# A change to a kernel

A Trainium2 kernel in raw Bass. Each change is traced through the code before it is run; then its result is given, and at the end why.

## The inputs

From the reference program:

~~~python
kernel_name = 'mk_vit_tower_d1_tok_img256_03ee64'
~~~

The reference program's inputs, by name, type and shape:

~~~text
x: float32 [4, 256, 56, 56]
L0_tok_w1: float32 [768, 256]
L0_tok_b1: float32 [768]
L0_tok_w2: float32 [256, 256]
L0_tok_b2: float32 [256]
L0_tok_pos_emb: float32 [7, 7]
L0_attn_qkv_w: float32 [256, 768]
L0_attn_qkv_b: float32 [768]
L0_attn_proj_w: float32 [256, 256]
L0_attn_proj_b: float32 [256]
L0_attn_rpb_table: float32 [127, 8]
L0_ffn_attention_mask: float32 [8, 1, 1, 4096]
L0_ffn_wr: float32 [256, 1]
L0_ffn_br: float32 [1]
L0_ffn_w1: float32 [256, 1024]
L0_ffn_b1: float32 [1024]
L0_ffn_w2: float32 [1024, 256]
L0_ffn_b2: float32 [256]
~~~

## The kernel

This version passes the check below. Parts that the changes do not touch are left out, as marked.

~~~python
from contextlib import ExitStack
import concourse.bass as bass
from concourse import mybir
ALU = mybir.AluOpType
ACT = mybir.ActivationFunctionType
AX = mybir.AxisListType
F32 = mybir.dt.float32
F32R = mybir.dt.float32r
B = 4
C = 256
CT = C // 128
SIDE = 56
N = SIDE * SIDE
NH = 8
DH = C // NH
# ... lines 16 to 18 left out
UNITS = B * N // UNIT
HALFROW = SIDE // 2
CH = 448
CHUNKS = B * N // CH
PER_IMAGE = N // CH
QT = 112
NQ = CH // QT
G = 2
HG = NH // G
FIRST = 64
KT = 1 + (N - FIRST) // 128
SLOTS = 5
STACK = 3 * DH
HID = 4 * C
HT = HID // 128
KEEP = max(1, N // 2) - 1
# ... lines 35 to 37 left out
def view(dram, offset, dims):
    return bass.AP(dram.tensor, offset, dims)
ONE = 1
def start_counts(nc, sems, more=None):
    with nc.Block() as block:
        @block.vector
        def _(dve):
# ... lines 45 to 48 left out
def setup_tables(nc, d):
    with ExitStack() as ctx:
        sb = lambda n, s, t=F32: ctx.enter_context(nc.sbuf_tensor(n, s, t))
        sem = lambda n: ctx.enter_context(nc.semaphore(n))
# ... lines 53 to 66 left out
        def _(sp):
# ... lines 68 to 82 left out
            for v in (1, 3):
                for off in (half * GROUP, half):
                    for part in (0, 28):
                        sp.dma_start(table(v, off + part * GROUP, [[GROUP, 28], [1, 28]]), d.negs).then_inc(masked, 16)
                        sp.dma_start(table(v, off + part * GROUP + 28, [[GROUP, 28], [1, 28]]),
# ... lines 88 to 98 left out
        def _(act):
# ... lines 100 to 108 left out
            for g in range(G):
                act.dma_start(d.corner[g, :, 0], corner_hi[:, g * HG:(g + 1) * HG, :].bitcast(F32)).then_inc(corner_out, 16)
                act.dma_start(d.corner[g, :, 1], corner_lo[:, g * HG:(g + 1) * HG, :].bitcast(F32)).then_inc(corner_out, 16)
            act.wait_ge(corner_out, 16 * 2 * G)
        @block.vector
        def _(dve):
# ... lines 115 to 125 left out
def window_attention(nc, d):
    with ExitStack() as ctx:
# ... lines 128 to 130 left out
        def sem(name):
            sems.append(ctx.enter_context(nc.semaphore(name)))
            return sems[-1]
# ... lines 134 to 137 left out
        ones = sb("ones", [GROUP, DH])
# ... lines 139 to 166 left out
        SCALE = 1.0 / float(DH) ** 0.5
        @block.sync
        def _(sp):
# ... lines 170 to 178 left out
            def pair(m, last_row):
# ... lines 180 to 189 left out
            def body(m, last_row, more):
                pair(m, last_row)
# ... lines 192 to 196 left out
            rows = UNITS // B // 2
            with sp.Fori(0, B - 1) as b:
                with sp.Fori(0, rows - 1) as r:
                    body(b * rows + r, 0, True)
                body(b * rows + rows - 1, 1, True)
            with sp.Fori(0, rows - 1) as r:
                body((B - 1) * rows + r, 0, True)
            body(B * rows - 1, 1, False)
# ... lines 205 to 207 left out
        def _(pool):
# ... lines 209 to 222 left out
        def _(pe):
# ... lines 224 to 244 left out
            def scores(n, u, half):
# ... lines 246 to 248 left out
                for c in range(CT):
                    for j in range(4):
                        rows = slice(32 * j, 32 * j + 32)
                        q = qk[u][rows, c, half * GROUP:(half + 1) * GROUP]
                        kk = qk[u][rows, CT + c, half * GROUP:(half + 1) * GROUP]
# ... lines 254 to 263 left out
            def weigh(n, u, half):
# ... lines 265 to 267 left out
                for c in range(CT):
                    for j in range(4):
                        nc.tensor.matmul(ps_t[32 * j:32 * j + 32, 0, c * GROUP:(c + 1) * GROUP],
                                         v[u][:, half, (4 * c + j) * DH:(4 * c + j + 1) * DH],
# ... lines 272 to 277 left out
            def unit(n, u, more):
                scores(n, u, 1)
# ... lines 280 to 289 left out
                if more:
                    scores(n + 1, 1 - u, 0)
# ... lines 292 to 295 left out
            scores(0, 0, 0)
# ... lines 297 to 302 left out
        def _(dve):
# ... lines 304 to 352 left out
        def _(act):
# ... lines 354 to 393 left out
def project_qkv(nc, d):
    with ExitStack() as ctx:
# ... lines 396 to 398 left out
        def sem(name):
            sems.append(ctx.enter_context(nc.semaphore(name)))
            return sems[-1]
# ... lines 402 to 416 left out
        xnT = sb("xnT", [128, CT, CH])
        full = [sb(f"full{i}", [128, CH]) for i in range(2)]
        hi = [sb(f"hi{i}", [128, CH], F32R) for i in range(2)]
        lo = [sb(f"lo{i}", [128, CH], F32R) for i in range(2)]
# ... lines 421 to 438 left out
        SCALE = float(DH) ** -0.5
        @block.sync
        def _(sp):
# ... lines 442 to 450 left out
            def stores(m):
                sp.wait_ge(h_kept, ONE + 2 * m + 2)
                sp.dma_start(d.h1[m], h1[:, :, :]).then_inc(h_out, 16)
                for job in range(QK):
                    sp.wait_ge(hi_ready, ONE + QK * m + job + 1)
                    sp.dma_start((d.q, d.k)[job // CT][job % CT, 0][:, bass.ds(m * CH, CH)], hi[job % 2][:, :].bitcast(F32)).then_inc(parts_out[job % 2], 16)
                    sp.wait_ge(lo_ready, ONE + QK * m + job + 1)
                    sp.dma_start((d.q, d.k)[job // CT][job % CT, 1][:, bass.ds(m * CH, CH)], lo[job % 2][:, :].bitcast(F32)).then_inc(parts_out[job % 2], 16)
# ... lines 459 to 475 left out
        def _(pool):
# ... lines 477 to 498 left out
        def _(pe):
# ... lines 500 to 519 left out
            def project(m):
                pe.wait_ge(xT_kept, ONE + CT * (m + 1))
                for job in range(QK):
                    pe.wait_ge(full_ready, ONE + QK * m + job - job % 2)
                    for c in range(CT):
                        mm = nc.tensor.matmul(ps_q[:, job % 2, 0:CH], w[:, c, job * 128:(job + 1) * 128],
# ... lines 526 to 547 left out
        def _(dve):
# ... lines 549 to 552 left out
                    dve.wait_ge(h_ready, ONE + 2 * m + a + 1)
                    nc.vector.tensor_tensor(h1[:, 2 * a:2 * a + 2, :].rearrange("p r c -> p (r c)"), ps_h[0:QT, a, :],
                                            bias_out[:, 0:2, :].rearrange("p r c -> p (r c)"),
                                            ALU.add).then_inc(h_kept, 1)
                dve.wait_ge(h_kept, ONE + 2 * m + 2)
                for r in range(NQ):
                    nc.vector.bn_stats(stats[:, r, :], h1[:, r, :]).then_inc(stats_ready, 1)
                dve.wait_ge(stats_ready, ONE + NQ * (m + 1))
                nc.vector.tensor_tensor(both[:, :, :], stats[:, :, 1:3], stats[:, :, 4:6], ALU.add).then_inc(mv_ready, 1)
                nc.vector.tensor_tensor(apart[:, :], stats[:, :, 1], stats[:, :, 4], ALU.subtract).then_inc(mv_ready, 1)
                dve.wait_ge(mv_ready, ONE + 5 * m + 2)
                nc.vector.tensor_scalar(mean[:, :], both[:, :, 0], 0.5, None, ALU.mult).then_inc(mv_ready, 1)
                nc.vector.tensor_scalar(within[:, :], both[:, :, 1], 1.0 / C, EPS, ALU.mult,
                                        ALU.add).then_inc(mv_ready, 1)
                nc.vector.scalar_tensor_tensor(out=between[:, :], in0=apart[:, :], scalar=0.25, in1=apart[:, :],
                                               op0=ALU.mult, op1=ALU.mult).then_inc(mv_ready, 1)
                dve.wait_ge(mv_ready, ONE + 5 * (m + 1))
                nc.vector.tensor_tensor(veps[:, :], within[:, :], between[:, :], ALU.add).then_inc(veps_ready, 1)
                dve.wait_ge(rstd_ready, ONE + m + 1)
                dve.wait_ge(xT_ready, ONE + CT * m)
                for r in range(NQ):
                    nc.vector.tensor_scalar(xn[:, r, :], h1[:, r, :], mean[:, r:r + 1], rstd[:, r:r + 1],
                                            ALU.subtract, ALU.mult).then_inc(xn_ready, 1)
            def high(m):
                for job in range(QK):
                    dve.wait_ge(full_ready, ONE + QK * m + job + 1)
                    dve.wait_ge(lo_ready, ONE + QK * m + job - job % 2)
                    dve.wait_ge(parts_out[job % 2], ONE + 32 * (QK // 2 * m + job // 2))
                    nc.vector.tensor_copy(hi[job % 2][:, :], full[job % 2][:, :]).then_inc(hi_ready, 1)
            def keep_v(m):
                dve.wait_ge(v_out, ONE + 16 * m)
                for a in range(2):
                    dve.wait_ge(v_ready, ONE + 2 * m + a + 1)
                    nc.vector.tensor_tensor(v[:, 2 * a:2 * a + 2, :].rearrange("p r c -> p (r c)"), ps_v[0:QT, a, :],
                                            bias_v[:, 0:2, :].rearrange("p r c -> p (r c)"),
                                            ALU.add).then_inc(v_kept, 1)
            nc.vector.tensor_scalar(bias_col[:, 0:CT], bias_col[:, 0:CT], SCALE, None, ALU.mult).then_inc(bias_set, 1)
            norm(0)
            with dve.Fori(0, CHUNKS - 1) as m:
                norm(m + 1)
                high(m)
                keep_v(m)
            high(CHUNKS - 1)
            keep_v(CHUNKS - 1)
        @block.scalar
        def _(act):
            def keep_xT(m):
                act.wait_ge(v_ready, ONE + 2 * m)
                for c in range(CT):
                    act.wait_ge(xT_ready, ONE + CT * m + c + 1)
                    nc.scalar.activation(xnT[:, c, :], ps_x[:, c, 0:CH], ACT.Copy).then_inc(xT_kept, 1)
            def keep(m):
                for job in range(QK):
                    act.wait_ge(q_ready, ONE + QK * m + job + 1)
                    act.wait_ge(lo_ready, ONE + QK * m + job - job % 2)
                    nc.scalar.activation(full[job % 2][:, :], ps_q[:, job % 2, 0:CH], ACT.Identity,
                                         bias=bias_col[:, job:job + 1],
                                         scale=SCALE if job < CT else 1.0).then_inc(full_ready, 1)
            act.wait_ge(bias_set, ONE + 1)
            keep_xT(0)
            with act.Fori(0, CHUNKS - 1) as m:
                keep(m)
                keep_xT(m + 1)
            keep(CHUNKS - 1)
BLK = 128
AHEAD = 5 * BLK
PHASES = B * G
# ... lines 620 to 627 stand in the diff
    for s, blocks in enumerate(GROUP_BLOCKS):
        entries += [("max", s, blocks[0], j, c) for j in range(HG) for c in range(PER_IMAGE)]
        for p in range(2):
            entries += [("max", s, r, j, c) for r in blocks[1:] for j in (2 * p, 2 * p + 1) for c in range(PER_IMAGE)]
            entries.append(("turn", s, p))
    for e in [e for e in entries if e[0] == "turn"]:
        at = entries.index(e)
        entries.remove(e)
        entries.insert(min(len(entries), at + TURN_AFTER), e)
    maxes, need = 0, [MAX_EACH * (blocks[-1] + 1) + spill for blocks, spill in zip(GROUP_BLOCKS, SPILLS)]
    need[-1] -= SPILLS[-1]
    for n, e in enumerate(entries):
        maxes += e[0] == "max"
        if maxes == need[len(ends)] and (n + 1 == len(entries) or entries[n + 1][0] == "max"):
            ends.append(n + 1)
    begins = [SPILLS[-1]] + ends[:-1]
    slots = [[(e, 0) for e in range(a, z)] for a, z in zip(begins, ends)]
    slots[-1] += [(e, 1) for e in range(SPILLS[-1])]
    return entries, slots
def full_attention(nc, d):
    with ExitStack() as ctx:
        sb = lambda n, s, t=F32: ctx.enter_context(nc.sbuf_tensor(n, s, t))
        ps = lambda n, s: ctx.enter_context(nc.psum_tensor(n, s, F32))
        sems = []
        def sem(name):
            sems.append(ctx.enter_context(nc.semaphore(name)))
            return sems[-1]
        keys = [sb(f"keys{u}", [STACK + 1, HG, N], F32R) for u in range(2)]
        queries = [sb(f"queries{u}", [STACK + 1, HG, AHEAD], F32R) for u in range(2)]
        values = [sb(f"values{u}", [128, KT, HG * DH]) for u in range(2)]
        corner_hi = sb("corner_hi3", [128, HG, BLK], F32R)
        corner_lo = sb("corner_lo3", [128, HG, BLK], F32R)
        prob = sb("prob3", [128, SLOTS, HG, CH])
        tile_sum = [sb(f"tile_sum{i}", [128, HG, CH]) for i in range(2)]
        ident = sb("ident3", [128, 128])
        ident_r = sb("ident_r", [128, 128], F32R)
        ones = sb("ones3", [128, 2, DH])
        tops = sb("tops", [BLK, HG, 4, PER_IMAGE])
        shift = sb("shift", [BLK, 2, KT, 2])
# ... lines 667 to 674 stand in the diff
        ps_d = ps("ps_d", [128, 512])
        s_ready, exp_done, tile_used, d_used, summed = (
            sem("s_ready3"), sem("exp_done"), sem("tile_used"), sem("d_used"), sem("summed"))
        m_ready, m_used, shift_ready = sem("m_ready"), sem("m_used"), sem("shift_ready")
# ... lines 679 to 685 stand in the diff
        out_out = [sem(f"out_out{u}") for u in range(2)]
        HALVES = PER_IMAGE * PHASES
        TILES = HG * KT
        SUMS = len(SUM_TILES)
        D_ITEMS = SUMS + 1
        BEHIND = SLOTS - 1
        RECIPS = 8
        NORMALIZE_AT = 21
# ... lines 694 to 700 stand in the diff
        block = ctx.enter_context(nc.Block())
        class Half:
            def __init__(self, n, k):
                q, r = divmod(k, ROUND)
                self.h = n * ROUND + k
                self.hm = r
                self.s = r % PER_IMAGE
                self.g = r // PER_IMAGE
                self.b = n + q
                self.p = n * G + (G * q + self.g)
                self.u = self.g
                self.v = r % 2
                self.has_before = not (n is FIRST_ROUND and k == 0)
                self.has_next = not (n is FIRST_ROUND and k == HALVES - 1)
        FIRST_ROUND = 0
        def halves(engine, half):
            half(Half(FIRST_ROUND, 0))
            with engine.Fori(0, B - 1) as n:
                for k in range(1, ROUND + 1):
                    half(Half(n, k))
            for k in range((B - 1) * ROUND + 1, B * ROUND):
                half(Half(FIRST_ROUND, k))
        def after(x):
            n = Half(FIRST_ROUND, x.hm + 1)
            n.h = x.h + 1
            wraps = x.s == PER_IMAGE - 1
            n.p = x.p + int(wraps)
            n.b = x.b + int(wraps and x.g == 1)
            return n
        def last_phase(x):
            return isinstance(x.h, int) and x.h >= HALVES - PER_IMAGE
        def score_bank(hm, i):
            return (i + hm) % SB
        def bank_before(hm, i):
            if i >= SB:
                return i - SB + 1
            before = (hm - 1) % ROUND
            return max(k for k in range(TILES) if score_bank(before, k) == score_bank(hm, i)) + 1 - TILES
        def keys_of(t):
# ... lines 740 to 745 stand in the diff
                if t in tiles:
                    return n + max(1, tiles.index(t))
                n += adds
        @block.sync
        def _(sp):
            def load_keys(x, j):
                for row, part in ((0, 0), (DH, 1), (2 * DH, 0)):
                    sp.dma_start(keys[x.u][row:row + DH, j, :].bitcast(F32),
                                 d.k[x.g, part, j * DH:(j + 1) * DH, bass.ds(x.b * N, N)]).then_inc(k_in[x.u][j], 16)
            def load_values(x):
                cols = slice(x.g * HG * DH, (x.g + 1) * HG * DH)
                sp.dma_start(values[x.u][0:FIRST, 0, :], d.v_rows[x.b, 0:FIRST, cols]).then_inc(v_in[x.u], 16)
                sp.dma_start(values[x.u][:, 1:KT, :],
                             d.v_rows[x.b, FIRST:N, cols].rearrange("(t p) c -> p t c", p=128)).then_inc(v_in[x.u], 16)
# ... lines 760 to 769 stand in the diff
                                 d.q[x.g, part, :, bass.ds(x.b * N, BLK)].rearrange("(j d) n -> d j n", j=HG)
                                 ).then_inc(ahead_in, 16)
            def load_corner(x):
                sp.dma_start(corner_hi[:, :, :].bitcast(F32), d.corner[x.g, :, 0]).then_inc(corner_in, 16)
                sp.dma_start(corner_lo[:, :, :].bitcast(F32), d.corner[x.g, :, 1]).then_inc(corner_in, 16)
            def shifts(x, p):
                sp.wait_ge(m_used, ONE + ENTRIES * x.p + entry_of_turn(x.s, p) + 1)
                for j in range(2):
                    sp.dma_start(queries[x.v][STACK:STACK + 1, 2 * p + j, 0:4 * BLK].bitcast(F32),
                                 shift_rows[p][j:8:2, :].bitcast(F32)).then_inc(shift_in[p], 16)
            def store(x):
                sp.wait_ge(out_ready, ONE + x.h + 1)
                sp.dma_start(d.a2[G * PER_IMAGE * x.b + G * x.s + x.g], out[x.v][:, :]).then_inc(out_out[x.v], 16)
            def half(x):
                y = after(x)
                if x.has_next:
                    sp.wait_ge(s_ready, ONE + TILES * x.h)
                    load_queries(y)
                    if y.s == PER_IMAGE - 1 and not last_phase(y):
                        load_ahead(after(y))
                    more = not last_phase(x)
                    if more and x.s < HG:
                        load_keys(phase_after(x), x.s)
                    if more and x.s == 1:
                        load_corner(phase_after(x))
                    if more and x.s == HG:
                        load_values(phase_after(x))
                    shifts(y, 0)
                if x.has_before:
                    store(half_before(x))
                if x.has_next:
                    shifts(y, 1)
            def phase_after(x):
                y = Half(FIRST_ROUND, (x.hm // PER_IMAGE + 1) * PER_IMAGE)
                y.p, y.b = x.p + 1, x.b + x.g
                return y
            def half_before(x):
                y = Half(FIRST_ROUND, (x.hm - 1) % ROUND)
                y.h = x.h - 1
                y.b = x.b - int(x.hm == 0)
                return y
            first = Half(FIRST_ROUND, 0)
            load_queries(first)
            for j in range(HG):
                load_keys(first, j)
            load_corner(first)
            load_values(first)
            for p in range(2):
                shifts(first, p)
            halves(sp, half)
            store(Half(FIRST_ROUND, HALVES - 1))
            for u in range(2):
                sp.wait_ge(out_out[u], ONE + 8 * HALVES)
        @block.gpsimd
        def _(pool):
            nc.gpsimd.memset(ident[:, :], 0.0).then_inc(id_zero, 1)
            pool.wait_ge(id_zero, ONE + 1)
            nc.gpsimd.affine_select(out=ident[:, :], in_=ident[:, :], compare_op=ALU.not_equal, fill=1.0, base=0,
                                    pattern=[[-1, 128]], channel_multiplier=1).then_inc(id_set, 1)
            pool.wait_ge(id_set, ONE + 1)
            nc.gpsimd.tensor_copy(ident_r[:, :], ident[:, :]).then_inc(idr_set, 1)
            pool.wait_ge(idr_set, ONE + 1)
            nc.gpsimd.memset(ones[:, 1, :], 1.0).then_inc(rows_set, 1)
            for u in range(2):
                pool.wait_ge(rows_set, ONE + u + 1)
                nc.gpsimd.memset(keys[u][STACK:STACK + 1, :, :].bitcast(F32), 1.0).then_inc(rows_set, 1)
            def normalize(h, v):
                pool.wait_ge(recip_done, ONE + RECIPS * (h + 1))
                nc.gpsimd.tensor_tensor(out[v][:, :], out[v][:, :], den[:, :], ALU.mult).then_inc(out_ready, 1)
            def half(x):
                n = 0
                for k, tiles in enumerate(SUM_TILES):
                    if x.has_before or k > 1:
                        pool.wait_ge(d_used, ONE + x.h * D_ITEMS + (k if k > 1 else k - 1))
                    for before, t in zip(tiles, tiles[1:]):
                        pool.wait_ge(exp_done, ONE + x.h * TILES + HG * (t + 1))
                        left = prob[:, before % SLOTS, :, :]
                        if before != tiles[0]:
                            pool.wait_ge(summed, ONE + x.h * ADDS_HALF + n)
                            left = tile_sum[k % 2][:, :, :]
                        nc.gpsimd.tensor_tensor(tile_sum[k % 2][:, :, :], left, prob[:, t % SLOTS, :, :],
                                                ALU.add).then_inc(summed, 1)
                        n += 1
                        if t == NORMALIZE_AT and x.has_before:
                            normalize(x.h - 1, 1 - x.v)
            half(Half(FIRST_ROUND, 0))
            half(Half(FIRST_ROUND, 1))
            with pool.Fori(1, HALVES // 2) as h:
                for v in range(2):
                    x = Half(FIRST_ROUND, 2 + v)
                    x.h = 2 * h + v
                    half(x)
            normalize(HALVES - 1, (HALVES - 1) % 2)
        @block.tensor
        def _(pe):
            pe.wait_ge(idr_set, ONE + 1)
            def score(x, t, j):
                at, k = keys_of(t)
                i = HG * t + j
                if t == 0 and j % 2 == 0:
                    pe.wait_ge(shift_in[j // 2], ONE + 32 * (x.h + 1))
                if x.has_before or i >= SB:
                    pe.wait_ge(exp_done, ONE + x.h * TILES + bank_before(x.hm, i))
                o = ps_s[0:k, score_bank(x.hm, i), :]
                last = t == KT - 1 and x.s == 0
                own = (CH * x.s) % BLK
                mm = nc.tensor.matmul(o[:, 0:CH], keys[x.u][:, j, at:at + k], queries[x.v][:, j, own:own + CH],
                                      start=True, stop=not last, skip_group_check=last)
                if last:
                    for part in (corner_hi, corner_lo):
                        mm = nc.tensor.matmul(o[:, 0:BLK], ident_r[:, :], part[:, j, :],
                                              start=False, stop=part is corner_lo, skip_group_check=True)
                mm.then_inc(s_ready, 1)
            def weigh(x, t):
                pe.wait_ge(exp_done, ONE + x.h * TILES + HG * (t + 1))
                if t == 0:
                    pe.wait_ge(o_kept, ONE + x.h)
                    if x.s == 0:
                        pe.wait_ge(v_in[x.u], ONE + 32 * (x.b + 1))
                for j in range(HG):
                    mm = nc.tensor.matmul(ps_o[j * DH:(j + 1) * DH, 0:CH], values[x.u][:, t, j * DH:(j + 1) * DH],
                                          prob[:, t % SLOTS, j, :], start=(t == 0), stop=(t == KT - 1))
                mm.then_inc(tile_used, 1)
            def total(x, k):
                if k == 0:
                    pe.wait_ge(den_kept, ONE + x.h)
                else:
                    pe.wait_ge(summed, ONE + x.h * ADDS_HALF + sum(ADDS[:k]))
                for j in range(HG):
                    moving = prob[:, 0, j, :] if k == 0 else tile_sum[(k - 1) % 2][:, j, :]
                    mm = nc.tensor.matmul(ps_d[j * DH:(j + 1) * DH, 0:CH], ones[:, int(k > 0), :], moving,
                                          start=(k == 0), stop=(k == SUMS))
# ... lines 902 to 935 stand in the diff
                    mm = nc.tensor.matmul(o[:, CH - BLK:CH], corner_hi[:, j, :], ident_r[:, :],
                                          start=False, stop=True, skip_group_check=True)
                mm.then_inc(m_ready, 1)
            bursts = {i: [] for i in range(TILES)}
            for t in range(0, KT, 2):
                i = HG * min(t + 2, KT) + 3
                bursts[i % TILES] += [(weigh, k, i >= TILES) for k in range(t, min(t + 2, KT))]
            bursts[HG * 4 + 3].append((total, 0, False))
            for k, tiles in enumerate(SUM_TILES):
                i = HG * tiles[-1] + 15
                while not bursts[i % TILES]:
                    i += 1
                bursts[i % TILES].append((total, k + 1, i >= TILES))
            for i in bursts:
                bursts[i].sort(key=lambda item: not item[2])
            def half(x):
                y = after(x)
                slot = [(e, n) for e, n in slots[y.s] if not (n and last_phase(y))] if x.has_next else []
                done = 0
                for i in range(TILES):
                    score(x, i // HG, i % HG)
                    while done < len(slot) and (done + 1) * TILES <= (i + 1) * len(slot):
                        fill(y, *slot[done])
                        done += 1
                    for what, k, of_before in bursts[i]:
                        if not of_before:
                            what(x, k)
                        elif x.has_before:
                            what(before(x), k)
            def before(x):
                y = Half(FIRST_ROUND, (x.hm - 1) % ROUND)
                y.h = x.h - 1
                return y
            for e in range(slots[0][-1][0] + 1):
                fill(Half(FIRST_ROUND, 0), e, 0)
            pe.wait_ge(ones_set, ONE + 5)
            pe.wait_ge(rows_set, ONE + 3)
            halves(pe, half)
            end = Half(FIRST_ROUND, HALVES - 1)
            weigh(end, KT - 1)
            for i in range(TILES):
                for what, k, of_before in bursts[i]:
                    if of_before and what is total:
                        total(end, k)
        @block.scalar
        def _(act):
            def keep_den(h):
                act.wait_ge(d_used, ONE + D_ITEMS * (h + 1))
                act.wait_ge(out_ready, ONE + h)
                nc.scalar.activation(den[:, :], ps_d[:, 0:CH], ACT.Copy).then_inc(den_kept, 1)
            def half(x):
                for t in range(KT):
                    at, k = keys_of(t)
                    act.wait_ge(tile_used, ONE + x.h * KT + t)
                    if t > SLOTS:
                        act.wait_ge(summed, ONE + x.h * ADDS_HALF + added(t - SLOTS))
                    elif t == SLOTS:
                        act.wait_ge(d_used, ONE + x.h * D_ITEMS + 1)
                    elif x.has_before:
                        act.wait_ge(summed, ONE + (x.h - 1) * ADDS_HALF + added(t + KT - SLOTS))
                    for j in range(HG):
                        i = HG * t + j
                        act.wait_ge(s_ready, ONE + x.h * TILES + i + 1)
                        nc.scalar.activation(prob[0:k, t % SLOTS, j, :], ps_s[0:k, score_bank(x.hm, i), 0:CH],
                                             ACT.Exp).then_inc(exp_done, 1)
                    if t == 3 and x.has_before:
                        keep_den(x.h - 1)
            halves(act, half)
            keep_den(HALVES - 1)
        @block.vector
# ... lines 1006 to 1022 stand in the diff
                    dve.wait_ge(m_used, ONE + ENTRIES * p + e + 1)
                    nc.vector.tensor_reduce(shift[:, j // 2, blocks[0]:blocks[-1] + 1, :].rearrange("q b j -> q j b"),
                                            tops[:, pair, 0:len(blocks), :],
                                            AX.X, ALU.max, negate=True).then_inc(shift_ready, 1)
            def keep_out(h, v):
                dve.wait_ge(tile_used, ONE + BEHIND + KT * (h + 1))
                dve.wait_ge(out_out[v], ONE + 8 * (h - v))
                nc.vector.tensor_copy(out[v][:, :], ps_o[:, 0:CH]).then_inc(o_kept, 1)
            def recip(h, piece):
                w = CH // RECIPS
                if piece == 0:
# ... lines 1034 to 1051 stand in the diff
            nc.vector.memset(ones[FIRST:128, 0, :], 0.0).then_inc(ones_set, 1)
            for u in range(2):
                nc.vector.memset(values[u][FIRST:128, 0, :], 0.0).then_inc(ones_set, 1)
            nc.vector.memset(prob[FIRST:128, 0, :, :], 0.0).then_inc(ones_set, 1)
            dve.wait_ge(tops_set, ONE + 2)
            for e in range(slots[0][-1][0] + 1):
                take(Half(FIRST_ROUND, 0), e, 0)
            halves(dve, half)
            end = HALVES - 1
            keep_out(end, end % 2)
            for piece in range(RECIPS):
                recip(end, piece)
def gated_ffn(nc, d):
    with ExitStack() as outer:
        osb = lambda n, s, t=F32: outer.enter_context(nc.sbuf_tensor(n, s, t))
        xnT = osb("xnT4", [128, CHUNKS, CT, CH])
        gate = osb("gate", [QT, B, PER_IMAGE * NQ])
        project_out(nc, d, xnT, gate)
        ffn(nc, d, xnT, gate)
def project_out(nc, d, xnT, gate):
    with ExitStack() as ctx:
        sb = lambda n, s, t=F32: ctx.enter_context(nc.sbuf_tensor(n, s, t))
        ps = lambda n, s: ctx.enter_context(nc.psum_tensor(n, s, F32))
        sems = []
        def sem(name):
            sems.append(ctx.enter_context(nc.semaphore(name)))
            return sems[-1]
        w = sb("w_proj", [128, CT, C])
        bias = sb("bias_proj", [QT, NQ, C])
        w_gate = sb("w_gate", [QT, C])
        b_gate = sb("b_gate", [QT, 1])
        ident = sb("ident4", [128, 128])
        minus_half = sb("minus_half4", [QT, NQ])
        aT = [sb(f"aT4{i}", [128, G, CH]) for i in range(2)]
        h1 = [sb(f"h1b{i}", [QT, NQ, C]) for i in range(2)]
        h1b = sb("h1_biased", [QT, NQ, C])
        h2 = [sb(f"h2{i}", [QT, NQ, C]) for i in range(2)]
        stats = sb("stats4", [QT, NQ, 6])
        both = sb("both4", [QT, NQ, 2])
        apart, mean, within, between = (sb(n, [QT, NQ]) for n in ("apart4", "mean4", "within4", "between4"))
        veps = sb("veps4", [QT, NQ])
        rstd = sb("rstd4", [QT, NQ])
        xn = [sb(f"xn4{i}", [QT, NQ, C]) for i in range(2)]
        base = [sb(f"base{i}", [QT, NQ, C]) for i in range(2)]
        product = sb("product", [QT, NQ, C])
        dots = sb("dots", [QT, NQ])
        ps_h = ps("ps_h4", [128, 2, 512])
        ps_x = ps("ps_x4", [128, 2, 512])
        consts_in, id_zero, id_set, half_set = sem("consts_in4"), sem("id_zero4"), sem("id_set4"), sem("half_set4")
        a_in = [sem(f"a_in4{i}") for i in range(2)]
        biased, h_ready, h_kept = sem("biased"), sem("h_ready4"), sem("h_kept4")
        stats_ready, mv_ready, veps_ready, rstd_ready, xn_ready = (
            sem("stats_ready4"), sem("mv_ready4"), sem("veps_ready4"), sem("rstd_ready4"), sem("xn_ready4"))
        xT_ready, xT_kept, base_ready = sem("xT_ready4"), sem("xT_kept4"), sem("base_ready")
        base_out = [sem(f"base_out{i}") for i in range(2)]
        dots_ready, gate_ready, gate_out = sem("dots_ready"), sem("gate_ready"), sem("gate_out")
        start_counts(nc, sems, {base_ready: 1, xT_ready: CT})
        block = ctx.enter_context(nc.Block())
        @block.sync
        def _(sp):
            sp.dma_start(w[:, :, :], d.w_proj.rearrange("(t p) n -> p t n", p=128)).then_inc(consts_in, 16)
            sp.dma_start(bias[:, :, :], view(d.b_proj, 0, [[0, QT], [0, NQ], [1, C]])).then_inc(consts_in, 16)
            sp.dma_start(w_gate[:, :], view(d.w_gate, 0, [[0, QT], [1, C]])).then_inc(consts_in, 16)
            sp.dma_start(b_gate[:, :], view(d.b_gate, 0, [[0, QT], [1, 1]])).then_inc(consts_in, 16)
            def load(m, i):
                for g in range(G):
                    sp.dma_start(aT[i][:, g, :], d.a2[2 * m + g]).then_inc(a_in[i], 16)
# ... lines 1119 to 1141 left out
        def _(pool):
# ... lines 1143 to 1173 left out
        def _(pe):
# ... lines 1175 to 1204 left out
        def _(act):
            with act.Fori(0, CHUNKS) as m:
                for c in range(CT):
                    act.wait_ge(xT_ready, ONE + CT * (m + 1) + c + 1)
                    nc.scalar.activation(xnT[:, m, c, :], ps_x[:, c, 0:CH], ACT.Copy).then_inc(xT_kept, 1)
        @block.vector
        def _(dve):
# ... lines 1212 to 1246 left out
            with dve.Fori(0, CHUNKS // 2) as m2:
                for i in range(2):
                    m = 2 * m2 + i
                    norm(m, i, flat[:, bass.ds(m * NQ, NQ)])
def ffn(nc, d, xnT, gate):
    with ExitStack() as ctx:
# ... lines 1253 to 1255 left out
        def sem(name):
            sems.append(ctx.enter_context(nc.semaphore(name)))
            return sems[-1]
        TILES = N // QT
# ... lines 1260 to 1263 left out
        row = [sb(f"gate_row{i}", [QT, N]) for i in range(2)]
        own = sb("own", [QT, TILES])
        hits = sb("hits", [QT, 2, N], mybir.dt.bfloat16)
        ties = sb("ties", [QT, 2, QT], mybir.dt.bfloat16)
        count = sb("count", [QT, TILES, 4])
        rank = sb("rank", [QT, TILES])
        kept = sb("kept", [QT, TILES])
        earlier = sb("earlier", [QT, QT])
        base = [sb(f"base5{i}", [QT, NQ, C]) for i in range(3)]
        coefs = [sb(f"coefs{i}", [QT, TILES]) for i in range(2)]
        hT = sb("hT", [128, HT, CH])
# ... lines 1275 to 1287 left out
        OPS = 4 * TILES - 2
        BUFFER = [j % 2 for j in range(PER_IMAGE - 1)] + [2]
        USES = [BUFFER.count(i) for i in range(3)]
        @block.sync
        def _(sp):
            sp.dma_start(row[0][:, :], view(d.gate, 0, [[0, QT], [1, N]])).then_inc(row_in[0], 16)
# ... lines 1294 to 1298 left out
            sp.dma_start(row[1][:, :], view(d.gate, N, [[0, QT], [1, N]])).then_inc(row_in[1], 16)
# ... lines 1300 to 1304 left out
            def image(b, last=False):
                for j in range(PER_IMAGE):
                    after = [k for k in range(j + 1, j + 1 + PER_IMAGE) if BUFFER[k % PER_IMAGE] == BUFFER[j]][0]
                    store(PER_IMAGE * b + j)
                    if after < PER_IMAGE or not last:
                        load(PER_IMAGE * b + after, BUFFER[j])
            for j, i in [(0, 0), (1, 1), (PER_IMAGE - 1, 2)]:
                load(j, i)
            for b in range(B):
                if 2 <= b + 1 < B:
                    sp.wait_ge(counted, ONE + OPS * b)
                    sp.dma_start(row[(b + 1) % 2][:, :], view(d.gate, (b + 1) * N, [[0, QT], [1, N]])
# ... lines 1317 to 1320 left out
        def _(pool):
# ... lines 1322 to 1326 left out
        def _(pe):
            pe.wait_ge(consts_in, ONE + 64)
            def up(m, t):
# ... lines 1330 to 1333 left out
                for c in range(CT):
                    mm = nc.tensor.matmul(ps_h[:, t % 4, 0:CH], w_up[:, c, t * 128:(t + 1) * 128], xnT[:, m, c, :],
# ... lines 1336 to 1350 left out
        def _(act):
            act.wait_ge(consts_in, ONE + 64)
            with act.Fori(0, CHUNKS) as m:
                act.wait_ge(y_ready, ONE + NQ * m)
                for t in range(HT):
                    act.wait_ge(h_ready, ONE + HT * m + t + 1)
                    nc.scalar.activation(hT[:, t, :], ps_h[:, t % 4, 0:CH], ACT.Gelu_apprx_tanh,
                                         bias=b_up[:, t:t + 1]).then_inc(h_kept, 1)
        @block.vector
        def _(dve):
# ... lines 1361 to 1364 left out
            def compare(b, i):
                a, z = i * QT, (i + 1) * QT
                mine = own[:, i:i + 1]
                gates = row[b % 2]
                def tally(lo, hi, op, slot):
                    nc.vector.tensor_scalar(hits[:, i % 2, lo:hi], gates[:, lo:hi], mine, 0.0, op, ALU.add,
                                            accum_out=count[:, i, slot:slot + 1]).then_inc(counted, 1)
# ... lines 1372 to 1377 left out
                if i < TILES - 1:
                    tally(z, N, ALU.is_gt, 1)
# ... lines 1380 to 1391 left out
            def finish(b, j):
                m, i = PER_IMAGE * b + j, BUFFER[j]
# ... lines 1394 to 1409 left out
            for i in range(TILES):
                compare(0, i)
            settle(0)
            for b in range(B):
                if b + 1 < B:
                    take_own(b + 1)
                for j in range(PER_IMAGE):
# ... lines 1417 to 1424 left out
def vit_tower(nc, d):
# ... lines 1426 to 1430 left out
    d.corner = scratch("corner_parts", [G, 128, 2, HG, 128])
    d.a1 = scratch("window_out", [UNITS, 128, CT, UNIT])
    d.h1 = scratch("hidden1", [CHUNKS, QT, NQ, C])
    d.q = scratch("q_parts", [G, 2, 128, B * N])
    d.k = scratch("k_parts", [G, 2, 128, B * N])
    d.v = scratch("v_rows_dram", [CHUNKS, CH, C])
    d.v_rows = d.v.rearrange("(b k) n c -> b (k n) c", b=B)
    d.a2 = scratch("attention_out", [G * CHUNKS, 128, CH])
    d.base = scratch("base_rows", [CHUNKS, QT, NQ, C])
    d.gate = scratch("gate_rows", [B, N])
# ... lines 1441 to 1445 left out
def kernel(**inputs):
# ... lines 1447 to 1455 left out
    w1 = np.asarray(inputs["L0_tok_w1"]).reshape(DH, NH, 3, C)
    arrays = {
# ... lines 1458 to 1460 left out
        "b_tok": np.asarray(inputs["L0_tok_b1"]).reshape(DH, NH, 3).transpose(2, 1, 0).reshape(3 * C),
# ... lines 1462 to 1484 left out
    d.out = nc.dram_tensor("out", (CHUNKS, CH, C), F32, kind="ExternalOutput").ap()
    vit_tower(nc, d)
    r = run(nc, [launch], core_ids=[0])
    return r.results[0]["out"].reshape(B, N, C)
~~~

## The check

Each version is built for the chip and then run in the instruction-level simulator with its race detector on. The run must end, and the outputs must be finite and agree with the reference within bounds. A version can fail by a data race, a semaphore race, a deadlock, NaN or inf, wrong values, a read of memory that it has not written, or a refusal by the build. The simulator fills memory that was never written with NaN and refuses most reads of bytes that still belong to an earlier tile.

## Change 1, to the kernel above

~~~diff
--- before.py
+++ after.py
@@ -620,8 +620,8 @@
 GROUP_BLOCKS = [range(-(-7 * s // 2), -(-7 * (s + 1) // 2)) for s in range(PER_IMAGE)]
 TILE_BLOCK = [7 * s // 2 for s in range(PER_IMAGE)]
 MAX_EACH = HG * PER_IMAGE
-SPILLS = [10, 16, 10, 16, 10, 16, 10]
-TURN_AFTER = 4
+SPILLS = [10, 22, 10, 22, 10, 22, 16]
+TURN_AFTER = 3
 SUM_TILES = [(1, 2, 3, 4)] + [(t, t + 1, t + 2) for t in range(5, 23, 3)] + [(23, 24)]
 def max_entries():
     entries, ends = [], []
@@ -667,8 +667,8 @@
         shift_rows = [sb(f"shift_rows{p}", [8, BLK], F32R) for p in range(2)]
         den = sb("den3", [128, CH])
         out = [sb(f"out{i}", [128, CH]) for i in range(2)]
-        SB = 3
-        MB = 3
+        SB = 2
+        MB = 4
         ps_s = ps("ps_s3", [128, SB, 512])
         ps_m = ps("ps_m", [128, MB, 512])
         ps_o = ps("ps_o", [128, 512])
@@ -679,7 +679,8 @@
         id_zero, id_set, idr_set, ones_set, rows_set, tops_set = (
             sem("id_zero3"), sem("id_set3"), sem("idr_set"), sem("ones_set3"), sem("rows_set"), sem("tops_set"))
         k_in = [[sem(f"k_in{u}_{j}") for j in range(HG)] for u in range(2)]
-        v_in, q_in = [sem(f"v_in{u}") for u in range(2)], [sem(f"q_in{u}") for u in range(2)]
+        v_in = [sem(f"v_in{u}") for u in range(2)]
+        q_in = [[sem(f"q_in{v}_{pair}") for pair in range(2)] for v in range(2)]
         corner_in, ahead_in = sem("corner_in3"), sem("ahead_in")
         shift_in = [sem(f"shift_in{p}") for p in range(2)]
         o_kept, den_kept, recip_done, out_ready = sem("o_kept3"), sem("den_kept"), sem("recip_done"), sem("out_ready")
@@ -694,7 +695,7 @@
         ROUND = G * PER_IMAGE
         entries, slots = max_entries()
         ENTRIES = len(entries)
-        assert ENTRIES % MB == 0
+        assert 2 * ENTRIES % MB == 0
         ADDS = [len(tiles) - 1 for tiles in SUM_TILES]
         ADDS_HALF = sum(ADDS)
         start_counts(nc, sems, {tile_used: BEHIND})
@@ -740,6 +741,8 @@
             return (0, FIRST) if t == 0 else (FIRST + 128 * (t - 1), 128)
         def entry_of_turn(s, p):
             return entries.index(("turn", s, p))
+        def max_bank(u, e):
+            return (e + u * ENTRIES) % MB
         def added(t):
             n = 0
             for tiles, adds in zip(SUM_TILES, ADDS):
@@ -760,10 +763,12 @@
             def load_queries(x):
                 at = BLK * TILE_BLOCK[x.s]
                 w = min(AHEAD, N - at)
-                for row, part in ((0, 0), (DH, 0), (2 * DH, 1)):
-                    sp.dma_start(queries[x.v][row:row + DH, :, 0:w].bitcast(F32),
-                                 d.q[x.g, part, :, bass.ds(x.b * N + at, w)].rearrange("(j d) n -> d j n", j=HG)
-                                 ).then_inc(q_in[x.v], 16)
+                for pair in range(2):
+                    rows = slice(2 * pair * DH, 2 * (pair + 1) * DH)
+                    for row, part in ((0, 0), (DH, 0), (2 * DH, 1)):
+                        sp.dma_start(queries[x.v][row:row + DH, 2 * pair:2 * pair + 2, 0:w].bitcast(F32),
+                                     d.q[x.g, part, rows, bass.ds(x.b * N + at, w)].rearrange("(j d) n -> d j n", j=2)
+                                     ).then_inc(q_in[x.v][pair], 16)
             def load_ahead(x):
                 for row, part in ((0, 0), (DH, 0), (2 * DH, 1)):
                     sp.dma_start(queries[1 - x.v][row:row + DH, :, 4 * BLK:5 * BLK].bitcast(F32),
@@ -902,34 +907,34 @@
                 mm.then_inc(d_used, 1)
             def fill(y, e, next_phase):
                 kind, group, *what = entries[e]
-                p = y.p + next_phase
+                p, u = y.p + next_phase, (y.u + next_phase) % 2
                 if not (isinstance(p, int) and p == 0 and e < MB):
                     pe.wait_ge(m_used, ONE + ENTRIES * p + e - MB + 1)
                 if kind == "turn":
                     pair, = what
                     pe.wait_ge(shift_ready, ONE + 2 * PER_IMAGE * p + 2 * group + pair + 1)
                     base = TILE_BLOCK[group]
-                    nc.tensor.transpose(ps_m[0:8, e % MB, 0:BLK],
+                    nc.tensor.transpose(ps_m[0:8, max_bank(u, e), 0:BLK],
                                         shift[:, pair, base:base + 4, :].rearrange("q b j -> q (b j)"),
                                         ident[:, :]).then_inc(m_ready, 1)
                     return
                 r, j, c = what
-                u, v = (y.u + next_phase) % 2, (y.v + group + PER_IMAGE * next_phase - y.s) % 2
+                v = (y.v + group + PER_IMAGE * next_phase - y.s) % 2
                 very_first = isinstance(p, int) and p == 0 and group == 0
                 ahead = r == GROUP_BLOCKS[group][0] and not very_first
                 if group == 0 and r == 0 and c == 0:
                     pe.wait_ge(k_in[u][j], ONE + 48 * (y.b + int(next_phase and y.g == 1) + 1))
                     if j == 0 and not very_first:
                         pe.wait_ge(ahead_in, ONE + 48 * p)
-                if j == 0 and c == 0 and r == (0 if very_first else GROUP_BLOCKS[group][1]):
-                    pe.wait_ge(q_in[v], ONE + 24 * (y.h - y.v) + 48)
+                if j % 2 == 0 and c == 0 and r == (0 if very_first else GROUP_BLOCKS[group][1]):
+                    pe.wait_ge(q_in[v][j // 2], ONE + 24 * (y.h - y.v) + 48)
                 tile = queries[1 - v if ahead else v]
                 at = 4 * BLK if ahead else BLK * (r - TILE_BLOCK[group])
                 rows = min(BLK, N - BLK * r)
                 corner = r == 0 and c == PER_IMAGE - 1
                 if corner and j == 0:
                     pe.wait_ge(corner_in, ONE + 32 * (p + 1))
-                o = ps_m[0:rows, e % MB, :]
+                o = ps_m[0:rows, max_bank(u, e), :]
                 mm = nc.tensor.matmul(o[:, 0:CH], tile[0:STACK, j, at:at + rows], keys[u][0:STACK, j, c * CH:(c + 1) * CH],
                                       start=True, stop=not corner, skip_group_check=corner)
                 if corner:
@@ -1006,17 +1011,17 @@
         def _(dve):
             def take(y, e, next_phase):
                 kind, group, *what = entries[e]
-                p = y.p + next_phase
+                p, u = y.p + next_phase, (y.u + next_phase) % 2
                 dve.wait_ge(m_ready, ONE + ENTRIES * p + e + 1)
                 if kind == "turn":
                     pair, = what
                     dve.wait_ge(shift_in[pair], ONE + 32 * y.h)
-                    nc.vector.tensor_copy(shift_rows[pair][:, :], ps_m[0:8, e % MB, 0:BLK]).then_inc(m_used, 1)
+                    nc.vector.tensor_copy(shift_rows[pair][:, :], ps_m[0:8, max_bank(u, e), 0:BLK]).then_inc(m_used, 1)
                     return
                 r, j, c = what
                 blocks = GROUP_BLOCKS[group]
                 rows = min(BLK, N - BLK * r)
-                nc.vector.tensor_reduce(tops[0:rows, j, r - blocks[0], c:c + 1], ps_m[0:rows, e % MB, 0:CH],
+                nc.vector.tensor_reduce(tops[0:rows, j, r - blocks[0], c:c + 1], ps_m[0:rows, max_bank(u, e), 0:CH],
                                         AX.X, ALU.max).then_inc(m_used, 1)
                 if r == blocks[-1] and j % 2 == 1 and c == PER_IMAGE - 1:
                     pair = slice(j - 1, j + 1)
@@ -1034,18 +1039,20 @@
                     dve.wait_ge(den_kept, ONE + h + 1)
                 nc.vector.reciprocal(den[:, piece * w:(piece + 1) * w],
                                      den[:, piece * w:(piece + 1) * w]).then_inc(recip_done, 1)
-            FIRST_RECIP, RECIP_STEP, KEEP_AT = 24, 6, 4
+            KEEP_AT = 4
+            RECIP_SCORES = [2 * HG * (k + 3) + HG for k in range(RECIPS)]
             def half(x):
                 y = after(x)
                 slot = [(e, n) for e, n in slots[y.s] if not (n and last_phase(y))] if x.has_next else []
-                for at in range(max(len(slot), FIRST_RECIP + RECIP_STEP * RECIPS)):
+                pieces = [scores * len(slot) // TILES for scores in RECIP_SCORES]
+                for at in range(len(slot) + 1):
                     if at == KEEP_AT * int(x.has_next) and x.has_before:
                         keep_out(x.h - 1, 1 - x.v)
+                    for piece in range(RECIPS):
+                        if at == pieces[piece] and x.has_before:
+                            recip(x.h - 1, piece)
                     if at < len(slot):
                         take(y, *slot[at])
-                    piece, off = divmod(at - FIRST_RECIP, RECIP_STEP)
-                    if off == 0 and 0 <= piece < RECIPS and x.has_before:
-                        recip(x.h - 1, piece)
             nc.vector.memset(tops[:, :, :, :], 0.0).then_inc(tops_set, 1)
             nc.vector.memset(shift[:, :, :, :], 0.0).then_inc(tops_set, 1)
             nc.vector.memset(ones[0:FIRST, 0, :], 1.0).then_inc(ones_set, 1)
~~~

### Trace

Step 1. Hunks in order.
- SPILLS and TURN_AFTER: entry list and slot boundaries.
- SB 3→2, MB 3→4: banks of ps_s and ps_m.
- q_in becomes [v][pair].
- The assert becomes `2 * ENTRIES % MB == 0`.
- New `max_bank(u, e)`.
- load_queries is split into two head pairs.
- fill and take: bank index, u computed earlier, waits on q_in per pair.
- DVE half: the reciprocal pieces are placed by score position.

Step 2. Entries. GROUP_BLOCKS has 4,3,4,3,4,3,4 blocks, 25 in all. 25·28 = 700 maxes plus 14 turns gives ENTRIES = 714. 1428 % 4 = 0, so the assert holds. The running index of an entry is 714p+e, and 714 % 4 = 2, so its bank modulo 4 is e+2(p%2). `max_bank` gives e+714u, with u = g and `self.p = n * G + (G * q + self.g)`, so the parity of p is u. With next_phase, p+1 goes with (u+1)%2. After hm = 13, Half(.,14) has g = 0 and u = 0. Banks therefore rotate without a break. The wait `ENTRIES * p + e - MB + 1` names entry e−4, the previous owner of that bank. Only p = 0, e < 4 skips it.

Step 3. PSUM space: 2+4+1+1 = 8 banks, as 3+3+1+1 before.

Step 4. Is ps_s with SB = 2 overwritten too soon? Bank (i+hm)%2. For i ≥ 2 the wait is i−1, which is the exp of item i−2. For i = 0, hm = 1: the bank is 1 and before is hm 0, so k = 99 and the offset is 0: all 100 exps of the last half. For i = 1: k = 98, offset −1. At hm = 0 before is 13 and k = 99 again. Item 0 shares its bank with the previous item 99, and the computed wait covers that.

Step 5. Can the shorter lead deadlock PE and ACT? If ACT stalls at item 4t, PE still reaches the bursts up to 4t+1. ACT tile t needs weigh(t−5), issued no later than i = 4(t−3)+3 = 4t−9. Tile 5 needs total(0) at i = 19, below 21. Tiles 0–3 need weighs 20–23 of the previous half, at 91 and 99; tile 4 needs weigh 24 at i = 3. Item 99 needs tile 19 weighed (at 83 or earlier) and added(19), whose Pool set waits for total(4) at 67. keep_den after tile 3 needs total(8) at burst 11. total(8) needs the last half's adds only. No cycle appears.

Step 6. Slots. maxes end at 112+10, 196+22, 308+10, 392+22, 504+10, 588+22, 700. Lengths with turns: 108, 98, 102, 98, 102, 98, 92+16 = 108. Slot 0 begins at entry 16 and slot 6 carries entries 0–15 of the next phase. All spills are at most 22, below the 28 entries of a first block, so every spilled entry is an `ahead` read. A turn stands 4 entries after its last max, inside spills of 10 or more; turn (6,1) is clamped to the end.

Step 7. Turn order: turn e waits for m_used of entry e−4, the last max of its pair, and for shift_ready of the reduce right after that take. DVE issues that reduce before taking e−3, so nothing circles. For (6,1) the last max is e−1, already filled by PE, so DVE can take it.

Step 8. Spilled reads of queries. Slot y.s = 1, group 2, block 7: v = 1−y.v, tile = queries[y.v], columns 512:640. TILE_BLOCK[1] is 3, and 3+4 = 7. The others match: 4, 11, 14, 18, 21. The 22 spilled entries reach j = 2 and j = 3. Are both pairs waited for? In the same slot `j % 2 == 0 and c == 0 and r == GROUP_BLOCKS[group][1]` fires at j = 0, and in the second half of the list at j = 2, both before the spill. At the very first group it fires at r = 0 for j = 0 and 2.

Step 9. Counts of q_in: three DMAs of 16 per pair per use, 48; the wait is 24·(h−v)+48, that is 48·(uses before+1). No later load can fill it early: load_queries follows `s_ready, ONE + TILES * x.h`. PE scores read all four heads without their own wait on q_in, but both pair waits stand earlier in the PE stream.

Step 10. Shapes: source rows 0:64 and 64:128, "(j d) n" with j = 2 gives [32, 2, w]; the destination is [32, 2, w]. Heads 2·pair and 2·pair+1 match. Last group: w = 448, so columns 512:640 stay with load_ahead, which still loads all four heads; `ahead_in` is awaited at j = 0.

Step 11. WAR on queries: the load into queries[y.v] follows all scores of half x−1. Fills after score 99 of that half read queries[x.v], the other buffer, and the first-block fills that read queries[y.v] come early in the slot. PE completes matmuls in order, as the Trainium skill's TensorE page says, so s_ready covers those fills.

Step 12. The next-phase spill grows from 10 to 16, so j = 2 is now touched. k_in[u][2] is awaited at c = 0; load_keys for j = 2 was issued at x.s = 2, while the fills come at x.s = 5. The count 48·(b+wrap+1) fits. The corner at e = 6 waits for corner_in; e = 13 follows it. The corner load at x.s = 1 comes after slot 0 and after the score use in half 0.

Step 13. tops: do spilled writes meet an unread value? Pair reduces are issued on DVE right after the pair's last max, and any spilled take that rewrites that pair's part of tops stands behind the pair's turn: PE waits for shift_ready before that turn and DVE waits for its m_ready, so the reduce has completed by then. shift: the blocks of different groups are disjoint, and a block is rewritten a phase later, after its turns.

Step 14. Reciprocals. RECIP_SCORES are 28, 36 … 84. For len 98: pieces 27 … 82; for 108: 30 … 90. All lie within range(len+1), each met once, after keep_out at 4. Piece 0 waits for den_kept, which needs burst 11; PE can reach score 28 since DVE has taken entries up to there. In the last half len = 0: `range(1)`, keep_out at 0 and then all eight pieces, in that order. Half 0 has no has_before.

Step 15. Does a late piece 7 block Pool for ever? normalize sits after the add of t = 21; PE first needs an add behind it at burst 3 of the next half (total(7)), while piece 7 needs only entries filled by about score 84. keep_out at entry 4 needs weigh(24) at burst 3; PE would block only at entry 8, filled near score 7. SP's store waits for normalize, and shifts(y,1) behind it is needed only by the next half's scores and turns.

Step 16. No fault was found. The riskiest new access is score item 0 writing the bank just read by exp 99; `max(k for k in range(TILES) ...) + 1 - TILES` gives 0 and closes it. Next are the spilled j = 2, 3 reads, closed by the per-pair q_in wait. The forecast is a pass.

Verdict before the run: it passes the check (chance of passing: 92 in 100).

### Result

The version passed the check. It also gave the right result on a Trainium2 chip.

## Why change 1 passed

A near version failed with a semaphore race:

~~~text
SemaphoreRace: PE (I-3818) waits for semaphore $186 q_in1 >= 49, which can be met by SP (I-2128) (incremented it to 17), SP (I-2129) (incremented it to 33), SP (I-2130) (incremented it to 49) and also by SP (I-2131) (incremented it to 65), SP (I-2132) (incremented it to 81), SP (I-2133) (incremented it to 97): on hardware the wait may pass after either.
~~~

From that version to this one:

~~~diff
--- before.py
+++ after.py
@@ -680,5 +680,6 @@
             sem("id_zero3"), sem("id_set3"), sem("idr_set"), sem("ones_set3"), sem("rows_set"), sem("tops_set"))
         k_in = [[sem(f"k_in{u}_{j}") for j in range(HG)] for u in range(2)]
-        v_in, q_in = [sem(f"v_in{u}") for u in range(2)], [sem(f"q_in{u}") for u in range(2)]
+        v_in = [sem(f"v_in{u}") for u in range(2)]
+        q_in = [[sem(f"q_in{v}_{pair}") for pair in range(2)] for v in range(2)]
         corner_in, ahead_in = sem("corner_in3"), sem("ahead_in")
         shift_in = [sem(f"shift_in{p}") for p in range(2)]
@@ -768,5 +769,5 @@
                         sp.dma_start(queries[x.v][row:row + DH, 2 * pair:2 * pair + 2, 0:w].bitcast(F32),
                                      d.q[x.g, part, rows, bass.ds(x.b * N + at, w)].rearrange("(j d) n -> d j n", j=2)
-                                     ).then_inc(q_in[x.v], 16)
+                                     ).then_inc(q_in[x.v][pair], 16)
             def load_ahead(x):
                 for row, part in ((0, 0), (DH, 0), (2 * DH, 1)):
@@ -927,5 +928,5 @@
                         pe.wait_ge(ahead_in, ONE + 48 * p)
                 if j % 2 == 0 and c == 0 and r == (0 if very_first else GROUP_BLOCKS[group][1]):
-                    pe.wait_ge(q_in[v], ONE + 48 * (y.h - y.v) + 48 * (1 + j // 2))
+                    pe.wait_ge(q_in[v][j // 2], ONE + 24 * (y.h - y.v) + 48)
                 tile = queries[1 - v if ahead else v]
                 at = 4 * BLK if ahead else BLK * (r - TILE_BLOCK[group])
~~~

The easiest place to break is the split of `load_queries` into two head pairs. Each call now issues six DMAs: three for heads 0 and 1, then three for heads 2 and 3.

The near version let all six increment one `q_in[x.v]`. For the first use of buffer 1, `y.h - y.v` is 0, so its pair 0 wait is 1 + 48 = 49. The message says that I-2128 to I-2130 meet `q_in1 >= 49`, but that I-2131 to I-2133 can too. By issue order these are likely the pair 0 and pair 1 loads. The count therefore did not say which heads' queries had landed. The Trainium skill's DMA page gives the rule: completion is not in issue order, and DMAs in flight that share a semaphore can fill each other's count.

Here `.then_inc(q_in[x.v][pair], 16)` gives each pair its own semaphore. Three increments of 16 make 48 per use, and `pe.wait_ge(q_in[v][j // 2], ONE + 24 * (y.h - y.v) + 48)` asks for all of them. The next load of the same buffer stands behind `sp.wait_ge(s_ready, ONE + TILES * x.h)`, so it cannot raise the count early.

The bank changes hold as well: 714 entries leave 2 modulo 4, and `max_bank` adds `u * ENTRIES`, so the rotation runs on across phases.

The trace in hindsight. The forecast was right. Steps 8 and 9 decided it: the `j % 2 == 0` waits cover both pairs before the spilled reads, and each pair counts 48 alone. Step 9 did not spell out the race between pairs that a shared semaphore would bring.

Step 15 is false in one number: entry 8 is "filled near score 7". It is the ninth fill, so `(done + 1) * TILES <= (i + 1) * len(slot)` places it after score 9 for length 98 and after score 8 for 102 and 108. The burst at 3 still comes first, so the conclusion stands.

Step 16 ranked the score bank above the pair waits, which is where the near version failed. The simulator pass settles the deadlock doubts of steps 5, 7 and 15 for the simulator; the right result on the chip was seen separately.

To carry over. When one load is split into groups that are awaited separately, check that each group has its own semaphore, or that the later group's increments are ordered after the wait or after the increments it counts, because otherwise a lower threshold on a shared one can be met by the later group's DMAs. Then recount the increments per use against each wait.
